# A change to a kernel

A Trainium2 kernel in raw Bass. Each change is traced through the code before it is run; then its result is given, and at the end why.

## The inputs

From the reference program:

~~~python
kernel_name = 'mk_xattn_ffn_d1_seqx_r8_71bc03'
~~~

The reference program's inputs, by name, type and shape:

~~~text
x: float32 [16, 128, 128]
ctx_1024: float32 [16, 128, 128]
L0_xattn_Wq: float32 [8, 64]
L0_xattn_bq: float32 [64]
L0_xattn_Wk: float32 [8, 64]
L0_xattn_bk: float32 [64]
L0_xattn_Wv: float32 [8, 64]
L0_xattn_bv: float32 [64]
L0_xattn_Wo: float32 [1024, 128]
L0_xattn_bo: float32 [128]
L0_ffn_router_w: float32 [128, 8]
L0_ffn_wv: float32 [8, 128, 512]
L0_ffn_sv: float32 [8, 1, 512]
L0_ffn_w: float32 [8, 128, 512]
L0_ffn_s: float32 [8, 1, 512]
L0_ffn_w1: float32 [8, 512, 128]
L0_ffn_s1: float32 [8, 1, 128]
~~~

## The kernel

This version passes the check below. Parts that the changes do not touch are left out, as marked.

~~~python
from contextlib import ExitStack
import concourse.bass as bass
from concourse import mybir
ALU = mybir.AluOpType
ACT = mybir.ActivationFunctionType
AX_X = mybir.AxisListType.X
F32 = mybir.dt.float32
I32 = mybir.dt.int32
U32 = mybir.dt.uint32
F32R = mybir.dt.float32r
P = 128
NT = 16
G = 4
NG = NT // G
H = 16
HD = 8
DK = 64
QW = (HD + 1) * H
E = 8
F = 512
FC = F // P
TOP = 2
ROWW = P + 2
TOKENS = NT * P
REGION = TOKENS + P
TILES = (TOP * TOKENS + E * (P - 1)) // P
SPARE = TOP * G
assert SPARE >= TILES - TOP * TOKENS // P
ROWS = E * REGION + SPARE * P
NOWHERE = 1 << 20
XB = 12
EPS = 1e-5
SCALE = DK ** -0.5
def xattn_moe_kernel(nc, x, ctx, Wq, bq, Wk, bk, Wv, bv, Wo, bo, router_w, wv, sv, w, s, w1, s1, out):
    stack = ExitStack()
    with stack:
        def sb(name, shape, dt=F32):
            return stack.enter_context(nc.sbuf_tensor(name, shape, dt))
        def before_it(name, shape, dt):
            with nc.sbuf_tensor(name, shape, dt) as t:
                return t
        def sem(name):
            return stack.enter_context(nc.semaphore(name))
        bank = [stack.enter_context(nc.psum_tensor(f"bank{i}", [P, 512], F32)) for i in range(8)]
        routed = nc.dram_tensor("routed", [ROWS, ROWW], F32, kind="Internal").ap()
        expert_out = nc.dram_tensor("expert_out", [TOP * TOKENS, P], F32, kind="Internal").ap()
        ident = sb("ident", [P, P])
        ones = sb("ones", [P, P])
        before = sb("before", [P, P])
# ... lines 50 to 52 left out
        pause_dve, pause_act = sb("pause_dve", [P, 2]), sb("pause_act", [P, 1])
# ... lines 54 to 75 left out
        x_sb = sb("x_sb", [P, NT, P])
# ... lines 77 to 83 left out
        xn = sb("xn", [P, 2, P])
        xnT = sb("xnT", [P, 2, P])
# ... lines 86 to 96 left out
        stats2 = sb("stats2", [P, G, 6])
        mv2 = sb("mv2", [P, G, 2])
# ... lines 99 to 166 left out
        ctx_turned = sem("ctx_turned")
        xn_ready, xnT_psum, xnT_ready = sem("xn_ready"), sem("xnT_psum"), sem("xnT_ready")
        q_psum, q_ready, qk_ready = sem("q_psum"), sem("q_ready"), sem("qk_ready")
        s_psum, max_ready, s_shifted = sem("s_psum"), sem("max_ready"), sem("s_shifted")
        p_ready, inv_ready = sem("p_ready"), sem("inv_ready")
        pv_ready, z0_ready, z_ready = sem("pv_ready"), sem("z0_ready"), sem("z_ready")
        zT_psum, zT_ready, o_psum, x2_ready = (sem(n) for n in ("zT_psum", "zT_ready", "o_psum", "x2_ready"))
        sv_ready = sem("sv_ready")
        st2_ready, w1_scaled, g_scaled = sem("st2_ready"), sem("w1_scaled"), sem("g_scaled")
        g_hi_ready, v_hi_ready = sem("g_hi_ready"), sem("v_hi_ready")
        g_lo_ready, v_lo_ready = sem("g_lo_ready"), sem("v_lo_ready")
        mv2_ready, eps2_ready, rstd2_ready, shift2_ready = (
            sem(n) for n in ("mv2_ready", "eps2_ready", "rstd2_ready", "shift2_ready"))
        xn2_ready, carry_ready, meta_ready = sem("xn2_ready"), sem("carry_ready"), sem("meta_ready")
        rows_ready, xn2T_psum, xn2T_ready, logits_psum = (
# ... lines 182 to 189 left out
        y_sent = [sem(f"y_sent{b}") for b in range(XB)]
        xsT_psum, xsT_ready, gate_psum, val_psum = (
            sem(n) for n in ("xsT_psum", "xsT_ready", "gate_psum", "val_psum"))
        act_ready, hid_ready, hidT_psum, hidT_ready = (
            sem(n) for n in ("act_ready", "hid_ready", "hidT_psum", "hidT_ready"))
        xsT_lo_ready = sem("xsT_lo_ready")
        y_psum, yo_ready = sem("y_psum"), sem("yo_ready")
        got_rows = [sem(f"got_rows{g}") for g in range(NG)]
        pair_sum, fin_ready, stored = sem("pair_sum"), sem("fin_ready"), sem("stored")
        POOL_SET = 16
        HALF = E * F // 2
        assert E * F == NT * 2 * P
        AHEAD = 2
        NORM, LOGITS, PLACES = 7, 8, 9
        SENDS = {9: 2, 10: 3, 11: 3}
        assert sum(SENDS.values()) == G * TOP
        def tile_at(g, j, lag):
            t = g * G + (AHEAD + j - lag)
            if isinstance(t, int) and not 0 <= t < NT:
                return None
            return t, (AHEAD + j - lag) % 2
        def group_at(g, j, lag):
            if (AHEAD + j - lag) % G:
                return None
            n = g + (AHEAD + j - lag) // G
            return None if isinstance(n, int) and not 0 <= n < NG else (n,)
        def second_on(t):
            return not isinstance(t, int) or t >= 2
        def first_on(t):
            return not isinstance(t, int) or t >= 1
        def attention_steps(eng, step):
            for g in (-1, 0):
                for j in range(G):
                    step(g, j)
            with eng.Fori(1, NG - 1) as g:
                for j in range(G):
                    step(g, j)
            for g in (NG - 1, NG):
                for j in range(G):
                    step(g, j)
        SENT = 16 * G * TOP
        full = (TILES - 3) // XB
        assert TILES - 3 == full * XB
        def ffn_steps(eng, step):
            for k in range(-3, XB):
                step(0, k)
            with eng.Fori(1, full) as i:
                for k in range(XB):
                    step(i, k)
            for k in range(3):
                step(full, k)
        def ffn_tile(i, k, ahead):
            c = 1 + k + ahead
            if isinstance(i, int) and not 0 <= i * XB + c < TILES:
                return None
            return i * XB + c, c, i
        def uses(i, c):
            return i + (c // XB + 1)
        with nc.Block() as block:
            @block.sync
            def _(sp):
                for g in range(NG):
                    at = slice(g * G, g * G + G)
                    sp.dma_start(x_sb[:, at, :], x.rearrange("t p d -> p t d")[:, at, :]).then_inc(ld_x[g], 16)
                    sp.dma_start(ctx_sb[:, at, :], ctx.rearrange("t p d -> p t d")[:, at, :]).then_inc(ld_ctx[g], 16)
                sp.wait_ge(ld_ctx[NG - 1], 16)
# ... lines 256 to 269 left out
                def load(i, c):
                    if not (isinstance(i, int) and i == 0):
                        sp.wait_ge(y_sent[c], 16 * i)
                    r0 = sp.value_load(row_off[0:1, bass.ds(i * XB + c, 1)], min_val=0, max_val=ROWS - P)
                    sp.dma_start(xs[:, c, :], routed[bass.ds(r0, P), :]).then_inc(xs_loaded[c], 16)
# ... lines 275 to 289 left out
                for g in range(NG):
                    at = slice(G * g, G * g + G)
                    sp.wait_ge(fin_ready, g + 1)
                    sp.dma_start(out_rows[:, at, :], x_sb[:, at, :]).then_inc(stored, 16)
                sp.wait_ge(stored, 16 * NG)
            @block.gpsimd
            def _(pool):
                last_row, last_dest = pool.to_reg(ROWS - 1), pool.to_reg(TOP * TOKENS - 1)
                steps = [0]
                def built(ins):
                    steps[0] += 1
                    ins.then_inc(pool_set, 1)
                    pool.wait_ge(pool_set, steps[0])
# ... lines 303 to 323 left out
                built(pool.iota(tile_no[:, :, :], pattern=[[1, TILES], [0, E]], base=0, channel_multiplier=0,
                                allow_small_or_imprecise_dtypes=True))
                built(pool.memset(pad_rows[:, :], 0.0))
                built(pool.iota(pad_rows[:, P:P + 1].bitcast(I32), pattern=[[0, 1]], base=NOWHERE, channel_multiplier=0))
                assert steps[0] == POOL_SET
                assert 16 * SPARE == SENT and SPARE == 2 * G
                def spare_tile(n):
                    r0 = E * REGION + n * P
                    pool.dma_start(routed[r0:r0 + P, :], pad_rows[:, :]).then_inc(scattered, 16)
# ... lines 333 to 338 left out
                def step(g, j):
                    if a := tile_at(g, j, 1):
                        t, b = a
                        if isinstance(t, int) and t == 0:
                            pool.wait_ge(ctx_turned, NG)
                        pool.wait_ge(p_ready, t + 1)
                        if second_on(t):
                            pool.wait_ge(z0_ready, t - 1)
                        pool.tensor_tensor(
                            pv[:, b, :, :].rearrange("p (h i) g -> p h i g", h=H),
                            probs[:, b, :, :].unsqueeze(2).to_broadcast([P, H, HD, H]),
                            ctx_ig[:, t, :, :].unsqueeze(1).to_broadcast([P, H, HD, H]), ALU.mult).then_inc(pv_ready, 1)
                    a = group_at(g, j, NORM - 1)
                    if last := group_at(g, j, NORM - 2):
                        a = last if last[0] == NG - 1 else a
                    if a and (a == last or a[0] < NG - 1):
                        n, = a
                        pool.wait_ge(mv2_ready, n * G + G)
                        pool.tensor_tensor(vtmp2[:, :], mv2[:, :, 1], eps[:, 0:G], ALU.add).then_inc(eps2_ready, 1)
                        pool.wait_ge(eps2_ready, n + 1)
                        pool.tensor_tensor(rstd2[:, :], vtmp2[:, :], minus_half[:, 0:G], ALU.pow).then_inc(rstd2_ready, 1)
                    if isinstance(g, int) and g <= 0:
                        spare_tile((g + 1) * G + j)
                    sent = 0
                    for lag, many in SENDS.items():
                        if a := group_at(g, j, lag):
                            n, = a
                            if sent == 0:
                                pool.wait_ge(rows_ready, (n + 2) * TOP)
                                pool.wait_ge(meta_ready, (n + 1) * 2)
                                pool.wait_ge(pos_ready, n + 2)
                            for m in range(sent, sent + many):
                                pool.indirect_dma_start(
                                    out=routed[:, :],
                                    out_offset=bass.IndirectOffsetOnAxis(ap=pos[:, m % TOP, m // TOP:m // TOP + 1], axis=0),
                                    in_=rows[:, m // TOP, m % TOP, :], in_offset=None,
                                    bounds_check=last_row).then_inc(scattered, 16)
                        sent += many
                for t in range(-AHEAD, NT + max(SENDS)):
                    step((t - AHEAD) // G, (t - AHEAD) % G)
                for t in range(TILES):
                    pool.wait_ge(yo_ready, t + 1)
# ... lines 381 to 386 left out
            def _(act):
# ... lines 388 to 399 left out
                def turn(g):
                    at = slice(g * G, g * G + G)
                    act.wait_ge(ld_ctx[g], 16)
                    nc.scalar.copy(ctx_ig[:, at, :, :],
                                   ctx_sb[:, at, :].rearrange("p t (h i) -> p t i h", h=H)).then_inc(ctx_turned, 1)
                turn(0)
                def step(g, j):
                    if a := tile_at(g, j, -2):
                        t, b = a
                        if isinstance(t, int) and t % G == 0:
                            act.wait_ge(ln1_shift, t // G + 1)
                        if second_on(t):
                            act.wait_ge(xnT_psum, t - 1)
                        nc.scalar.activation(xn[:, b, :], x_sb[:, t, :], ACT.Identity, scale=rstd[:, bass.ds(t, 1)],
                                             bias=shift[:, bass.ds(t, 1)]).then_inc(xn_ready, 1)
                    if a := tile_at(g, j, -1):
                        t, b = a
                        act.wait_ge(q_psum, t + 1)
                        if second_on(t):
                            act.wait_ge(s_psum, t - 1)
                        nc.scalar.copy(q_sb[:, b, :, :].rearrange("p i h -> p (i h)"), bank[1][:, 0:QW]).then_inc(q_ready, 1)
                    if a := tile_at(g, j, -2):
                        t, b = a
                        act.wait_ge(xnT_psum, t + 1)
                        if second_on(t):
                            act.wait_ge(q_psum, t - 1)
                        nc.scalar.copy(xnT[:, b, :], bank[0][:, 0:P]).then_inc(xnT_ready, 1)
                    if isinstance(g, int) and g == -1 and j > 0:
                        turn(j)
                    if a := tile_at(g, j, 1):
                        t, b = a
                        act.wait_ge(s_shifted, t + 1)
                        if second_on(t):
                            act.wait_ge(z0_ready, t - 1)
                        nc.scalar.activation(probs[:, b, :, :], shifted[:, b, :, :], ACT.Exp).then_inc(p_ready, 1)
                    if a := group_at(g, j, NORM):
                        n, = a
                        act.wait_ge(shift2_ready, n + 1)
                        act.wait_ge(rows_ready, (n + 1) * TOP)
                        act.wait_ge(xn2T_psum, n + 1)
                        for m in range(G):
                            t = n * G + m
                            nc.scalar.activation(xn2[:, m, :], x_sb[:, t, :], ACT.Identity, scale=rstd2[:, m:m + 1],
                                                 bias=shift2[:, m:m + 1]).then_inc(xn2_ready, 1)
                    if a := group_at(g, j, LOGITS):
                        n, = a
                        act.wait_ge(logits_shifted, n + 1)
                        nc.scalar.activation(r3[:, :, :], r2[:, :, :], ACT.Exp).then_inc(logits_exp, 1)
                    if isinstance(g, int) and (g, j) in ((-1, 3), (0, 0)):
                        half = slice(0, HALF) if g < 0 else slice(HALF, 2 * HALF)
                        act.wait_ge(g_scaled, 1 if g < 0 else 2)
                        nc.scalar.copy(g_hi[:, half], g_sb[:, half]).then_inc(g_hi_ready, 1)
                    if a := tile_at(g, j, 4):
                        t, b = a
                        if isinstance(t, int) and t == 0:
                            act.wait_ge(ld_w1, 16)
                            act.wait_ge(sv_ready, 1)
                            act.wait_ge(ld_wv, 16)
                            act.wait_ge(g_scaled, 2)
                        for c in range(2):
                            chunk = w1_sb[:, bass.ds((t * 2 + c) * P, P)]
                            nc.scalar.activation(chunk, chunk, ACT.Copy, scale=sv_col[:, bass.ds(t * 2 + c, 1)]).then_inc(w1_scaled, 1)
                        share = bass.ds(t * 2 * P, 2 * P)
                        nc.scalar.copy(v_hi[:, share], v_sb[:, share]).then_inc(v_hi_ready, 1)
                    if a := tile_at(g, j, 2):
                        t, b = a
                        act.wait_ge(zT_psum, t + 1)
                        if second_on(t):
                            act.wait_ge(o_psum, t - 1)
                        nc.scalar.copy(zT[:, b, :], bank[4][:, 0:P]).then_inc(zT_ready, 1)
                    if a := tile_at(g, j, 2):
                        t, b = a
                        act.wait_ge(o_psum, t + 1)
                        nc.scalar.copy(x_sb[:, t, :], bank[5][:, 0:P]).then_inc(x2_ready, 1)
                    if a := group_at(g, j, NORM):
                        n, = a
                        act.wait_ge(xn2T_psum, n + 2)
                        act.wait_ge(logits_psum, n + 1)
                        nc.scalar.copy(xn2T[:, :, :].rearrange("p t n -> p (t n)"), bank[6][:, :]).then_inc(xn2T_ready, 1)
                    if a := group_at(g, j, PLACES):
                        n, = a
                        act.wait_ge(xn2_ready, n * G + G)
                        act.wait_ge(scattered, (n + 1) * SENT)
                        for k in range(TOP):
                            nc.scalar.copy(rows[:, :, k, 0:P], xn2[:, :, :]).then_inc(rows_ready, 1)
                        nc.scalar.copy(rows_i[:, :, :, P], dest[:, bass.ds(n * G, G), :]).then_inc(meta_ready, 1)
                        act.wait_ge(gates_ready, n + 1)
                        nc.scalar.copy(rows[:, :, :, P + 1], gates[:, :, :]).then_inc(meta_ready, 1)
                attention_steps(act, step)
                nc.scalar.activation(pause_act[:, :], eps[:, 0:1], ACT.Gelu_apprx_tanh)
# ... lines 490 to 493 left out
                def ffn(i, k):
                    if a := ffn_tile(i, k, 2):
                        t, c, _ = a
                        act.wait_ge(xsT_psum, t + 1)
                        if second_on(t):
                            act.wait_ge(val_psum, t - 1)
                        nc.scalar.copy(xsT_hi[:, c % 2, :], bank[0][:, 0:P]).then_inc(xsT_ready, 1)
                    if a := ffn_tile(i, k, 1):
                        t, c, _ = a
                        act.wait_ge(gate_psum, t + 1)
                        if second_on(t):
                            act.wait_ge(hid_ready, t - 1)
                        nc.scalar.activation(act_sb[:, c % 2, :], bank[1 + c % 2][:, :],
                                             ACT.Gelu_apprx_tanh).then_inc(act_ready, 1)
                    if a := ffn_tile(i, k, 0):
                        t, c, _ = a
                        act.wait_ge(hidT_psum, t + 1)
                        if second_on(t):
                            act.wait_ge(y_psum, t - 1)
                        nc.scalar.copy(hidT[:, c % 2, :], bank[5][:, :]).then_inc(hidT_ready, 1)
                ffn_steps(act, ffn)
            @block.tensor
            def _(pe):
                pe.sem_inc(logits_psum, 1)
                pe.sem_inc(xn2T_psum, 1)
                pe.wait_ge(pool_set, 2)
                pe.wait_ge(ld_small, 16 * 6)
                nc.tensor.transpose(bank[0][0:DK, 0:HD + 1], q9[:, :], ident[0:HD + 1, 0:HD + 1])
                nc.tensor.transpose(bank[0][0:DK, 16:17 + HD], k9[:, :], ident[0:HD + 1, 0:HD + 1])
                nc.tensor.transpose(bank[0][:, 32:33 + HD], v9[:, :], ident[0:HD + 1, 0:HD + 1]).then_inc(setup_pe, 1)
                pe.wait_ge(setup_dve, 1)
                nc.tensor.matmul(bank[1][:, 0:HD + 1], qT_rep[:, :, :].rearrange("p h i -> p (h i)"), kT[:, :],
                                 start=True, stop=True)
                nc.tensor.matmul(bank[1][:, 16:17 + HD], bq_rep[:, :], kT[:, :], start=True, stop=True).then_inc(setup_pe, 1)
                pe.wait_ge(setup_dve, 2)
                pe.wait_ge(ld_sv, 16)
                nc.tensor.transpose(bank[6][:, 0:E * FC], sv_rows[:, :], ident[0:E * FC, 0:E * FC])
                pe.wait_ge(ld_wo, 16)
                for c in range(HD):
                    nc.tensor.matmul(bank[4][:, 0:P], wv_diag[:, c * P:c * P + P], wo_sb[:, c, :],
                                     start=(c == 0), stop=(c == HD - 1))
                for c in range(HD):
                    mm = nc.tensor.matmul(bank[5][0:1, 0:P], bv_col[:, :], wo_sb[:, c, :],
                                          start=(c == 0), stop=(c == HD - 1))
                mm.then_inc(setup_pe, 1)
                pe.wait_ge(setup_dve, 4)
                def step(g, j):
                    if a := tile_at(g, j, -1):
                        t, b = a
                        pe.wait_ge(xnT_ready, t + 1)
                        if first_on(t):
                            pe.wait_ge(q_ready, t)
                        nc.tensor.matmul(bank[1][:, 0:QW], xnT[:, b, :], q_proj[:, :, :].rearrange("p i h -> p (i h)"),
                                         start=True, stop=False)
                        nc.tensor.matmul(bank[1][:, 0:QW], ident[:, :], q_bias[:, :, :].rearrange("p i h -> p (i h)"),
                                         start=False, stop=True).then_inc(q_psum, 1)
                    if a := tile_at(g, j, -2):
                        t, b = a
                        pe.wait_ge(xn_ready, t + 1)
                        if first_on(t):
                            pe.wait_ge(xnT_ready, t)
                        nc.tensor.transpose(bank[0][:, 0:P], xn[:, b, :], ident[:, :]).then_inc(xnT_psum, 1)
                    if a := group_at(g, j, LOGITS):
                        n, = a
                        pe.wait_ge(xn2T_ready, n + 2)
                        pe.wait_ge(pos_ready, n + 1)
                        for m in range(G):
                            mm = nc.tensor.matmul(bank[7][:, m * E:m * E + E], xn2T[:, m, :], router[:, :],
                                                  start=True, stop=True)
                        mm.then_inc(logits_psum, 1)
                    if a := tile_at(g, j, 0):
                        t, b = a
                        pe.wait_ge(qk_ready, t + 1)
                        if second_on(t):
                            pe.wait_ge(s_shifted, t - 1)
                        nc.tensor.matmul(bank[2 + b][:, 0:H * H], ident[:, :],
                                         q_sb[:, b, HD, :].unsqueeze(2).to_broadcast([P, H, H]), start=True, stop=False)
                        for i in range(HD):
                            mm = nc.tensor.matmul(bank[2 + b][:, 0:H * H], ident[:, :], qk[:, b, i, :],
                                                  start=False, stop=(i == HD - 1))
                        mm.then_inc(s_psum, 1)
                    if a := group_at(g, j, LOGITS):
                        n, = a
                        pe.wait_ge(picked_ready, n + 1)
                        rank = bank[7][:, 64:64 + G * E]
                        flat = picked[:, :, :].rearrange("p t e -> p (t e)")
                        nc.tensor.matmul(rank, before[:, :], flat, start=True, stop=False)
                        for m in range(1, G):
                            nc.tensor.matmul(rank[:, m * E:], ones[:, :], flat[:, 0:(G - m) * E], start=False, stop=False)
                        nc.tensor.matmul(rank, ones[:, :], carry[:, :].unsqueeze(1).to_broadcast([P, G, E]),
                                         start=False, stop=True).then_inc(rank_psum, 1)
                    if a := tile_at(g, j, 2):
                        t, b = a
                        if isinstance(t, int) and t == 0:
                            pe.wait_ge(sv_ready, 1)
                        pe.wait_ge(z_ready, t + 1)
                        if first_on(t):
                            pe.wait_ge(zT_ready, t)
                        nc.tensor.transpose(bank[4][:, 0:P], z[:, b, :], ident[:, :]).then_inc(zT_psum, 1)
                    if a := tile_at(g, j, 2):
                        t, b = a
                        pe.wait_ge(zT_ready, t + 1)
                        if first_on(t):
                            pe.wait_ge(x2_ready, t)
                        nc.tensor.matmul(bank[5][:, 0:P], zT[:, b, :], o_proj[:, :], start=True, stop=False)
                        nc.tensor.matmul(bank[5][:, 0:P], ones[0:1, :], out_bias[:, :], start=False, stop=False)
                        nc.tensor.matmul(bank[5][:, 0:P], ident[:, :], x_sb[:, t, :], start=False, stop=True).then_inc(o_psum, 1)
                    if a := group_at(g, j, NORM):
                        n, = a
                        pe.wait_ge(xn2T_ready, n + 1)
                        for m in range(G):
                            pe.wait_ge(xn2_ready, n * G + (m + 1))
                            mm = nc.tensor.transpose(bank[6][:, m * P:m * P + P], xn2[:, m, :], ident[:, :])
                        mm.then_inc(xn2T_psum, 1)
                pe.wait_ge(ld_router, 16)
                attention_steps(pe, step)
                pe.wait_ge(carry_ready, NG)
                nc.tensor.matmul(bank[6][:, 0:E], ones[:, :], carry[:, :], start=True, stop=True).then_inc(counts_psum, 1)
                pe.wait_ge(table_ready, 1)
                pe.wait_ge(g_lo_ready, 2)
                pe.wait_ge(v_lo_ready, 1)
                pe.wait_ge(w1_scaled, E * FC)
                def ffn(i, k):
                    if a := ffn_tile(i, k, 2):
                        t, c, r = a
                        pe.wait_ge(xs_loaded[c % XB], uses(r, c) * 16)
                        if first_on(t):
                            pe.wait_ge(xsT_lo_ready, t)
                        nc.tensor.transpose(bank[0][:, 0:P], xs[:, c % XB, 0:P], ident[:, :]).then_inc(xsT_psum, 1)
                    if a := ffn_tile(i, k, 1):
                        t, c, _ = a
                        off = pe.value_load(w_off[0:1, bass.ds(t, 1)], min_val=0, max_val=(E - 1) * F)
                        at = bass.ds(off, F)
                        pe.wait_ge(xsT_lo_ready, t + 1)
                        if second_on(t):
                            pe.wait_ge(hid_ready, t - 1)
                        for psum, hi, lo, ready in ((bank[1 + c % 2], g_hi, g_lo, gate_psum),
                                                    (bank[3 + c % 2], v_hi, v_lo, val_psum)):
                            nc.tensor.matmul(psum[:, :], xsT_hi[:, c % 2, :], hi[:, at], start=True, stop=False)
                            nc.tensor.matmul(psum[:, :], xsT_hi[:, c % 2, :], lo[:, at], start=False, stop=False)
                            nc.tensor.matmul(psum[:, :], xsT_lo[:, c % 2, :], hi[:, at], start=False, stop=True).then_inc(ready, 1)
                    if a := ffn_tile(i, k, -1):
                        t, c, _ = a
                        off = pe.value_load(w_off[0:1, bass.ds(t, 1)], min_val=0, max_val=(E - 1) * F)
                        pe.wait_ge(hidT_ready, t + 1)
                        if first_on(t):
                            pe.wait_ge(yo_ready, t)
                        for n in range(FC):
                            mm = nc.tensor.matmul(bank[6][:, 0:P], hidT[:, c % 2, n * P:n * P + P],
                                                  w1_sb[:, bass.ds(off + n * P, P)], start=(n == 0), stop=(n == FC - 1))
                        mm.then_inc(y_psum, 1)
                    if a := ffn_tile(i, k, 0):
                        t, c, _ = a
                        pe.wait_ge(hid_ready, t + 1)
                        if first_on(t):
                            pe.wait_ge(hidT_ready, t)
                        for n in range(FC):
                            mm = nc.tensor.transpose(bank[5][:, n * P:n * P + P], hid[:, c % 2, n * P:n * P + P], ident[:, :])
                        mm.then_inc(hidT_psum, 1)
                ffn_steps(pe, ffn)
            @block.vector
            def _(dve):
                v = nc.vector
                chain = [0]
                def small(ins):
                    chain[0] += 1
                    ins.then_inc(setup_step, 1)
                    dve.wait_ge(setup_step, chain[0])
# ... lines 662 to 676 left out
                def statistics(g):
                    dve.wait_ge(ld_x[g], 16)
                    for t in range(g * G, g * G + G):
                        v.bn_stats(stats[:, t, :], x_sb[:, t, :]).then_inc(ln1_stats, 1)
                    for t in range(g * G, g * G + G):
                        dve.wait_ge(ln1_stats, t + 1)
                        v.bn_aggr(mv[:, t, :], stats[:, t, :]).then_inc(ln1_mv, 1)
                def shifts(g):
                    at = slice(g * G, g * G + G)
                    dve.wait_ge(ln1_rstd, g + 1)
                    dve.wait_ge(ln1_mv, g * G + G)
                    v.scalar_tensor_tensor(shift[:, at], mv[:, at, 0], -1.0, rstd[:, at], ALU.mult, ALU.mult).then_inc(ln1_shift, 1)
# ... lines 689 to 700 left out
                    shifts(g)
                def output_projection():
                    dve.wait_ge(setup_pe, 3)
                    dve.wait_ge(ld_bo, 16)
                    v.tensor_tensor(out_bias[:, :], bank[5][0:1, 0:P], bo_row[:, :], ALU.add)
                    v.tensor_copy(o_proj[:, :], bank[4][:, 0:P])
                    v.tensor_copy(sv_col[:, :], bank[6][:, 0:E * FC]).then_inc(sv_ready, 1)
                CHAIN = 13
                def step(g, j):
                    def wide(x):
                        return x.unsqueeze(2).to_broadcast
                    def normalised():
                        if a := tile_at(g, j, 2):
                            t, b = a
                            dve.wait_ge(pv_ready, t + 1)
                            v.tensor_reduce(z0[:, b, :], sums_in[:, b, :, :], AX_X, ALU.add).then_inc(z0_ready, 1)
                            dve.wait_ge(z0_ready, t + 1)
                            v.reciprocal(rowinv[:, b, :], z0[:, b, P:P + H]).then_inc(inv_ready, 1)
                            dve.wait_ge(inv_ready, t + 1)
                            if second_on(t):
                                dve.wait_ge(zT_psum, t - 1)
                            v.tensor_tensor(z[:, b, :].rearrange("p (h i) -> p h i", h=H),
                                            z0[:, b, 0:P].rearrange("p (h i) -> p h i", h=H),
                                            rowinv[:, b, :].unsqueeze(2).to_broadcast([P, H, HD]), ALU.mult).then_inc(z_ready, 1)
                    if a := tile_at(g, j, 0):
                        t, b = a
                        if isinstance(t, int) and t in (0, G):
                            dve.wait_ge(ctx_turned, 1 if t == 0 else NG)
                        dve.wait_ge(q_ready, t + 1)
                        if second_on(t):
                            dve.wait_ge(s_psum, t - 1)
                        v.tensor_tensor(qk[:, b, :, :].rearrange("p i (h g) -> p i h g", h=H),
                                        q_sb[:, b, 0:HD, :].unsqueeze(3).to_broadcast([P, HD, H, H]),
                                        ctx_ig[:, t, :, :].unsqueeze(2).to_broadcast([P, HD, H, H]),
                                        ALU.mult).then_inc(qk_ready, 1)
                    if a := tile_at(g, j, 1):
                        t, b = a
                        if isinstance(t, int) and t == 0:
                            dve.wait_ge(ld_wg, 16)
                            dve.wait_ge(ld_gs, 16)
                            for half in (slice(0, HALF), slice(HALF, 2 * HALF)):
                                v.tensor_tensor(g_sb[:, half], g_sb[:, half], g_scale[:, half], ALU.mult).then_inc(g_scaled, 1)
                        dve.wait_ge(s_psum, t + 1)
                        scores = bank[2 + b][:, 0:H * H].rearrange("p (h g) -> p h g", h=H)
                        v.tensor_reduce(neg_max[:, b, :], scores, AX_X, ALU.max, negate=True).then_inc(max_ready, 1)
                    else:
                        normalised()
                    if a := tile_at(g, j, 3):
                        t, b = a
                        dve.wait_ge(x2_ready, t + 1)
                        m = (AHEAD + j - 3) % G
                        v.bn_stats(stats2[:, m, :], x_sb[:, t, :]).then_inc(st2_ready, 1)
                    if a := tile_at(g, j, 1):
                        t, b = a
                        dve.wait_ge(max_ready, t + 1)
                        if second_on(t):
                            dve.wait_ge(p_ready, t - 1)
                        v.tensor_tensor(shifted[:, b, :, :], scores,
                                        neg_max[:, b, :].unsqueeze(2).to_broadcast([P, H, H]), ALU.add).then_inc(s_shifted, 1)
                        if isinstance(t, int) and t == 0:
                            output_projection()
                        if isinstance(t, int) and t in (1, 2):
                            half = slice((t - 1) * HALF, t * HALF)
                            dve.wait_ge(g_hi_ready, t)
                            v.tensor_tensor(g_lo[:, half], g_sb[:, half], g_hi[:, half], ALU.subtract).then_inc(g_lo_ready, 1)
                    if a := group_at(g, j, NORM):
                        n, = a
                        dve.wait_ge(rstd2_ready, n + 1)
                        v.scalar_tensor_tensor(shift2[:, :], mv2[:, :, 0], -1.0, rstd2[:, :],
                                               ALU.mult, ALU.mult).then_inc(shift2_ready, 1)
                        dve.wait_ge(shift2_ready, n + 1)
                    if a := tile_at(g, j, 3):
                        t, b = a
                        m = (AHEAD + j - 3) % G
                        dve.wait_ge(st2_ready, t + 1)
                        v.memset(pause_dve[:, 0:1], 0.0)
                        v.bn_aggr(mv2[:, m, :], stats2[:, m, :]).then_inc(mv2_ready, 1)
                    if a := group_at(g, j, LOGITS):
                        n, = a
                        logits = bank[7][:, 0:G * E].rearrange("p (t e) -> p t e", t=G)
                        dve.wait_ge(logits_psum, n + 2)
                        v.memset(pause_dve[:, 1:2], 0.0)
                        for m in range(G):
                            v.max(top8[:, m, :], logits[:, m, :]).then_inc(route_step, 1)
                        dve.wait_ge(route_step, n * CHAIN + 4)
                        v.tensor_tensor(r2[:, :, 0:E], logits, wide(top8[:, :, 0])([P, G, E]), ALU.subtract)
                        v.tensor_tensor(r2[:, :, E:], top8[:, :, 0:TOP], wide(top8[:, :, 0])([P, G, TOP]),
                                        ALU.subtract).then_inc(logits_shifted, 1)
                        for m in range(G):
# ... lines 790 to 795 left out
                        v.tensor_tensor(picked[:, :, :], pick[:, 0, :, :], pick[:, 1, :, :], ALU.add).then_inc(picked_ready, 1)
                    if a := group_at(g, j, PLACES):
                        n, = a
                        dve.wait_ge(scattered, (n + 1) * SENT)
# ... lines 800 to 805 left out
                        v.tensor_tensor(slot[:, :, :], rank, region0[:, :, :], ALU.add).then_inc(route_step, 1)
                        dve.wait_ge(route_step, n * CHAIN + 10)
                        v.tensor_tensor(slot_of[:, :, :, :], pick[:, :, :, :],
                                        slot[:, :, :].unsqueeze(1).to_broadcast([P, TOP, G, E]), ALU.mult).then_inc(route_step, 1)
                        v.reciprocal(r_inv[:, :], r_sum[:, :]).then_inc(route_step, 1)
                        v.tensor_tensor(carry[:, :], carry[:, :], group_sum[:, :], ALU.add).then_inc(carry_ready, 1)
                        dve.wait_ge(route_step, n * CHAIN + 12)
                        v.tensor_reduce(place[:, :, :], slot_of[:, :, :, :], AX_X, ALU.add).then_inc(route_step, 1)
                        v.tensor_tensor(gates[:, :, :], r3[:, :, E:], wide(r_inv[:, :])([P, G, TOP]), ALU.mult).then_inc(gates_ready, 1)
                        dve.wait_ge(route_step, n * CHAIN + 13)
                        v.tensor_copy(pos[:, :, :], place[:, :, :]).then_inc(pos_ready, 1)
                        dve.wait_ge(carry_ready, n + 1)
                    if tile_at(g, j, 1):
                        normalised()
                attention_steps(dve, step)
                tab = [0]
                def table(ins):
                    tab[0] += 1
                    ins.then_inc(table_step, 1)
                    dve.wait_ge(table_step, tab[0])
                dve.wait_ge(counts_psum, 1)
                counts = bank[6][:, 0:E]
                table(v.tensor_tensor(pad_off[:, :], counts, region0[:, 0, :], ALU.add))
                table(v.tensor_tensor(over[:, :, :], counts.unsqueeze(2).to_broadcast([P, E, NT]), tile_edges[:, :, :], ALU.is_gt))
                table(v.tensor_reduce(n_tiles[:, :], over[:, :, :], AX_X, ALU.add))
# ... lines 831 to 845 left out
                def ffn(i, k):
                    if a := ffn_tile(i, k, 2):
                        t, c, _ = a
                        dve.wait_ge(xsT_ready, t + 1)
                        if second_on(t):
                            dve.wait_ge(val_psum, t - 1)
                        v.tensor_tensor(xsT_lo[:, c % 2, :], bank[0][:, 0:P], xsT_hi[:, c % 2, :],
                                        ALU.subtract).then_inc(xsT_lo_ready, 1)
                    if a := ffn_tile(i, k, 1):
                        t, c, _ = a
                        dve.wait_ge(val_psum, t + 1)
                        dve.wait_ge(act_ready, t + 1)
                        if second_on(t):
                            dve.wait_ge(hidT_psum, t - 1)
                        v.tensor_tensor(hid[:, c % 2, :], bank[3 + c % 2][:, :], act_sb[:, c % 2, :],
# ... lines 861 to 868 left out
                for g in range(NG):
# ... lines 870 to 873 left out
                    dve.wait_ge(pair_sum, g + 1)
                    at = x_sb[:, G * g:G * g + G, :]
                    v.tensor_tensor(at, at, part, ALU.add).then_inc(fin_ready, 1)
_INS = ['x', 'ctx_1024', 'L0_xattn_Wq', 'L0_xattn_bq', 'L0_xattn_Wk', 'L0_xattn_bk', 'L0_xattn_Wv', 'L0_xattn_bv',
        'L0_xattn_Wo', 'L0_xattn_bo', 'L0_ffn_router_w', 'L0_ffn_wv', 'L0_ffn_sv', 'L0_ffn_w', 'L0_ffn_s',
        'L0_ffn_w1', 'L0_ffn_s1']
_OUTS = [((16, 128, 128), 'float32')]
def kernel(**inputs):
# ... lines 882 to 887 left out
    for name in _INS:
        a = _np.ascontiguousarray(inputs[name])
        arrays[f"in_{name}_dram"] = a
        args.append(nc.dram_tensor(f"in_{name}_dram", a.shape, _mybir.dt.from_np(a.dtype), kind="ExternalInput").ap())
    for i, (shape, dtype) in enumerate(_OUTS):
        dt = _mybir.dt.from_np(_np.dtype(dtype))
        args.append(nc.dram_tensor(f"out_{i}_dram", shape, dt, kind="ExternalOutput").ap())
# ... lines 895 to 899 left out
~~~

## The check

Each version is built for the chip and then run in the instruction-level simulator with its race detector on. The run must end, and the outputs must be finite and agree with the reference within bounds. A version can fail by a data race, a semaphore race, a deadlock, NaN or inf, wrong values, a read of memory that it has not written, or a refusal by the build. The simulator fills memory that was never written with NaN and refuses most reads of bytes that still belong to an earlier tile. The race detector takes semaphore waits and drains, with what follows from them, as order. Queue order serves between TensorE's matmuls and transposes, except in the row-tile case below; on another engine it does not order a compute instruction's write after an earlier compute instruction's read, whatever the distance. It also counts as data races, when nothing orders them, two engines on one PSUM bank and 32-partition quadrant, reads included; two matmuls from different row tiles of one tiling mode into one bank and quadrant; and two Pool instructions in which different Q7 cores both read or both write the same 16 partitions, the cores being counted from each operand's start partition. A wait on an engine's compute instruction covers its earlier compute instructions. Most reads of SBUF or PSUM bytes last written under another tensor's name are refused, padding included.

## Change 1, to the kernel above

~~~diff
--- before.py
+++ after.py
@@ -199,6 +199,7 @@
         POOL_SET = 16
         HALF = E * F // 2
         assert E * F == NT * 2 * P
+        KEEP = 5
         AHEAD = 2
         NORM, LOGITS, PLACES = 7, 8, 9
         SENDS = {9: 2, 10: 3, 11: 3}
@@ -418,12 +419,6 @@
                         if second_on(t):
                             act.wait_ge(s_psum, t - 1)
                         nc.scalar.copy(q_sb[:, b, :, :].rearrange("p i h -> p (i h)"), bank[1][:, 0:QW]).then_inc(q_ready, 1)
-                    if a := tile_at(g, j, -2):
-                        t, b = a
-                        act.wait_ge(xnT_psum, t + 1)
-                        if second_on(t):
-                            act.wait_ge(q_psum, t - 1)
-                        nc.scalar.copy(xnT[:, b, :], bank[0][:, 0:P]).then_inc(xnT_ready, 1)
                     if isinstance(g, int) and g == -1 and j > 0:
                         turn(j)
                     if a := tile_at(g, j, 1):
@@ -461,6 +456,12 @@
                             nc.scalar.activation(chunk, chunk, ACT.Copy, scale=sv_col[:, bass.ds(t * 2 + c, 1)]).then_inc(w1_scaled, 1)
                         share = bass.ds(t * 2 * P, 2 * P)
                         nc.scalar.copy(v_hi[:, share], v_sb[:, share]).then_inc(v_hi_ready, 1)
+                    if a := tile_at(g, j, -2):
+                        t, b = a
+                        act.wait_ge(xnT_psum, t + 1)
+                        if second_on(t):
+                            act.wait_ge(q_psum, t - 1)
+                        nc.scalar.copy(xnT[:, b, :], bank[0][:, 0:P]).then_inc(xnT_ready, 1)
                     if a := tile_at(g, j, 2):
                         t, b = a
                         act.wait_ge(zT_psum, t + 1)
@@ -537,6 +538,9 @@
                                           start=(c == 0), stop=(c == HD - 1))
                 mm.then_inc(setup_pe, 1)
                 pe.wait_ge(setup_dve, 4)
+                def keep_busy(n):
+                    for _ in range(n):
+                        nc.tensor.matmul(bank[4][:, 2 * P:3 * P], ident[:, :], ident[:, :], start=True, stop=True)
                 def step(g, j):
                     if a := tile_at(g, j, -1):
                         t, b = a
@@ -547,12 +551,10 @@
                                          start=True, stop=False)
                         nc.tensor.matmul(bank[1][:, 0:QW], ident[:, :], q_bias[:, :, :].rearrange("p i h -> p (i h)"),
                                          start=False, stop=True).then_inc(q_psum, 1)
-                    if a := tile_at(g, j, -2):
-                        t, b = a
-                        pe.wait_ge(xn_ready, t + 1)
-                        if first_on(t):
-                            pe.wait_ge(xnT_ready, t)
-                        nc.tensor.transpose(bank[0][:, 0:P], xn[:, b, :], ident[:, :]).then_inc(xnT_psum, 1)
+                    if tile_at(g, j, 0) and tile_at(g, j, 2):
+                        if isinstance(g, int) and (g, j) == (0, 0):
+                            pe.wait_ge(sv_ready, 1)
+                        keep_busy(KEEP)
                     if a := group_at(g, j, LOGITS):
                         n, = a
                         pe.wait_ge(xn2T_ready, n + 2)
@@ -572,6 +574,12 @@
                             mm = nc.tensor.matmul(bank[2 + b][:, 0:H * H], ident[:, :], qk[:, b, i, :],
                                                   start=False, stop=(i == HD - 1))
                         mm.then_inc(s_psum, 1)
+                    if a := tile_at(g, j, -2):
+                        t, b = a
+                        pe.wait_ge(xn_ready, t + 1)
+                        if first_on(t):
+                            pe.wait_ge(xnT_ready, t)
+                        nc.tensor.transpose(bank[0][:, 0:P], xn[:, b, :], ident[:, :]).then_inc(xnT_psum, 1)
                     if a := group_at(g, j, LOGITS):
                         n, = a
                         pe.wait_ge(picked_ready, n + 1)
@@ -584,8 +592,6 @@
                                          start=False, stop=True).then_inc(rank_psum, 1)
                     if a := tile_at(g, j, 2):
                         t, b = a
-                        if isinstance(t, int) and t == 0:
-                            pe.wait_ge(sv_ready, 1)
                         pe.wait_ge(z_ready, t + 1)
                         if first_on(t):
                             pe.wait_ge(zT_ready, t)
@@ -710,12 +716,27 @@
                     def wide(x):
                         return x.unsqueeze(2).to_broadcast
                     def normalised():
-                        if a := tile_at(g, j, 2):
-                            t, b = a
+                        out_of, stats_of = tile_at(g, j, 2), tile_at(g, j, 3)
+                        m = (AHEAD + j - 3) % G
+                        if out_of:
+                            t, b = out_of
                             dve.wait_ge(pv_ready, t + 1)
                             v.tensor_reduce(z0[:, b, :], sums_in[:, b, :, :], AX_X, ALU.add).then_inc(z0_ready, 1)
+                        if stats_of:
+                            t, b = stats_of
+                            dve.wait_ge(x2_ready, t + 1)
+                            v.bn_stats(stats2[:, m, :], x_sb[:, t, :]).then_inc(st2_ready, 1)
+                        if out_of:
+                            t, b = out_of
                             dve.wait_ge(z0_ready, t + 1)
                             v.reciprocal(rowinv[:, b, :], z0[:, b, P:P + H]).then_inc(inv_ready, 1)
+                        if stats_of:
+                            t, b = stats_of
+                            dve.wait_ge(st2_ready, t + 1)
+                            v.memset(pause_dve[:, 0:1], 0.0)
+                            v.bn_aggr(mv2[:, m, :], stats2[:, m, :]).then_inc(mv2_ready, 1)
+                        if out_of:
+                            t, b = out_of
                             dve.wait_ge(inv_ready, t + 1)
                             if second_on(t):
                                 dve.wait_ge(zT_psum, t - 1)
@@ -743,13 +764,8 @@
                         dve.wait_ge(s_psum, t + 1)
                         scores = bank[2 + b][:, 0:H * H].rearrange("p (h g) -> p h g", h=H)
                         v.tensor_reduce(neg_max[:, b, :], scores, AX_X, ALU.max, negate=True).then_inc(max_ready, 1)
-                    else:
+                    elif not group_at(g, j, NORM):
                         normalised()
-                    if a := tile_at(g, j, 3):
-                        t, b = a
-                        dve.wait_ge(x2_ready, t + 1)
-                        m = (AHEAD + j - 3) % G
-                        v.bn_stats(stats2[:, m, :], x_sb[:, t, :]).then_inc(st2_ready, 1)
                     if a := tile_at(g, j, 1):
                         t, b = a
                         dve.wait_ge(max_ready, t + 1)
@@ -769,12 +785,6 @@
                         v.scalar_tensor_tensor(shift2[:, :], mv2[:, :, 0], -1.0, rstd2[:, :],
                                                ALU.mult, ALU.mult).then_inc(shift2_ready, 1)
                         dve.wait_ge(shift2_ready, n + 1)
-                    if a := tile_at(g, j, 3):
-                        t, b = a
-                        m = (AHEAD + j - 3) % G
-                        dve.wait_ge(st2_ready, t + 1)
-                        v.memset(pause_dve[:, 0:1], 0.0)
-                        v.bn_aggr(mv2[:, m, :], stats2[:, m, :]).then_inc(mv2_ready, 1)
                     if a := group_at(g, j, LOGITS):
                         n, = a
                         logits = bank[7][:, 0:G * E].rearrange("p (t e) -> p t e", t=G)
@@ -815,7 +825,7 @@
                         dve.wait_ge(route_step, n * CHAIN + 13)
                         v.tensor_copy(pos[:, :, :], place[:, :, :]).then_inc(pos_ready, 1)
                         dve.wait_ge(carry_ready, n + 1)
-                    if tile_at(g, j, 1):
+                    if tile_at(g, j, 1) or group_at(g, j, NORM):
                         normalised()
                 attention_steps(dve, step)
                 tab = [0]
~~~

### Trace

Step 1. The hunks in order.
- `KEEP = 5`: a constant.
- ACT: the `xnT` copy (bank 0 to `xnT`, waits `xnT_psum`, `q_psum`, increments `xnT_ready`) moves from after the `q_sb` copy to just before the `zT` copy.
- PE: `keep_busy(n)` is added, writing `bank[4][:, 2*P:3*P]` from `ident`.
- PE: the `xn` transpose into bank 0 moves behind the score matmuls, and its old place holds `keep_busy(KEEP)`. The wait on `sv_ready` moves there from the lag 2 block.
- DVE: `bn_stats` and `bn_aggr` of lag 3 move into `normalised()`, touching `stats2`, `mv2`, `st2_ready`, `mv2_ready`, `pause_dve`. `normalised()` is now called at the end of a NORM step too.

Step 2. Numbering. Let s = 4g + j + 2, so `tile_at` at lag L gives tile s − L. s runs from −2 to 21. NORM for group n is at s = 4n+7, LOGITS at 4n+8, PLACES at 4n+9.

Step 3. Does `keep_busy` write bank 4 while another engine reads it? It runs for tiles s and s−2 both in range, so s = 2 to 15. Readers of bank 4 in this phase are DVE's `v.tensor_copy(o_proj[:, :], bank[4][:, 0:P])` and ACT's `zT` copy.
- At s = 2 PE first runs `pe.wait_ge(sv_ready, 1)`. That increment sits on the `sv_col` copy, later on DVE than the `o_proj` copy, so the wait covers both that read and the `out_bias` read of bank 5.
- At s = 3 the last ACT read is `zT` of tile 0. PE at s = 2 ran `pe.wait_ge(zT_ready, t + 1)` = 1 before the bank 5 matmuls, and `keep_busy` follows in program order.
- In the loop, at s = 8, the last read was tile 5, and PE at s = 7 waited for `zT_ready` 6. At s = 15 it is tile 12, waited as 13.
- The next ACT read waits for `zT_psum`, incremented by a transpose issued after `keep_busy`; matmuls complete in program order.
The bank is PE's alone while those matmuls run.

Step 4. Are the operands legal, and can the extra `start=True` spoil an accumulation? The matmul is fp32, 128 by 128 by 128, with 128 columns at byte 1024 of a 2 KiB bank. The Trainium skill says a first matmul clears the written bits of its bank and quadrants. The only other use of bank 4 here is a transpose at columns 0 to 127, which carries no partial sum across `keep_busy`; the setup accumulation ended earlier. `ident` was already awaited by `pe.wait_ge(pool_set, 2)` before its setup use. Columns 256 to 383 are never read in attention. All operands span 128 rows, so no row-tile change inside bank 4. In `ffn`, bank 4 is written afresh with `start=True`.

Step 5. Does the earlier wait for `sv_ready` close a cycle? It precedes PE's scores of tile 2. DVE issues `output_projection()` at s = 1 after `shifted` of tile 0, which needs `s_psum` 1 (PE s = 0), `q_ready` 2 (ACT s = 0) and loads. None needs PE at s = 2.

Step 6. Do the moved `xn` transpose and `xnT` copy make a cycle? PE at step s: the projection of tile s+1 needs `xnT_ready` s+2, from ACT step s−1. Scores of tile s need `qk_ready` s+1, the first DVE work of step s, which needs `q_ready` s+1 from ACT step s−1. The transpose of tile s+2 needs `xn_ready` s+3, the first ACT work of step s.
ACT ahead of its copy now needs `s_shifted` s (DVE step s, fed by PE step s−1), at NORM `shift2_ready`, at LOGITS `logits_shifted`. The last needs `logits_psum` from PE step s, issued before the scores and fed by `xn2T_ready` of ACT step s−1. At s = 1, `g_scaled` 1 comes from DVE after `q_ready` 2, which ACT gave at s = 0. At s = 4 the weight scaling waits for loads, `sv_ready` and `g_scaled`, all earlier. Every edge points to an earlier place.

Step 7. Are bank 0 and the two-slot buffers still ordered? The transpose of tile t waits for `xnT_ready` t, so bank 0 was read out. ACT overwrites `xn` only after `xnT_psum` t−1, and `xnT` only after `q_psum` t−1. All waits travelled with their blocks.

Step 8. Is `normalised()` called exactly once a step? With tile s−1 valid the `elif` is skipped and the end call runs. With no such tile and no NORM, the middle call runs only. With no such tile and NORM (s = 19) only the end call runs, with nothing in range. s = 17 handles output tile 15 and statistics tile 14, and s = 18 handles statistics tile 15. All 16 tiles pass.

Step 9. Can `bn_aggr` overwrite `mv2` too early? At s = 7 tile 4 goes to m = (2+1−3)%4 = 0, while group 0 is read by Pool's add and DVE's `shift2`. The NORM block precedes the end call, waiting for `rstd2_ready` 1 (Pool had awaited `eps2_ready`) and `shift2_ready` 1. Both readers are done. `stats2` slot 0 is rewritten there also; Pool's add had awaited `mv2_ready` 4, so the old `bn_aggr` read is covered through `rstd2_ready`. Slots 1 to 3 at s = 8 to 10 come later.

Step 10. Does moving the statistics lose an indirect order for `rstd2` and `shift2`? Pool writes `rstd2` of group n after `mv2_ready` 4n+4, given by DVE at step 4n+6 after its wait for `x2_ready` 4n+4. ACT's copy of tile 4n+3 is at its step 4n+5, behind the `xn2` reads of group n−1 at 4n+3. The same wait protects `shift2` at 4n+7.

Step 11. Same-engine hazards inside `normalised()`. `z0` of tile t overwrites what the multiply of t−2 read; DVE already waited for `z0_ready` t, posted behind that multiply. Reads of `z0`, `stats2`, `rowinv` each follow `z0_ready`, `st2_ready`, `inv_ready`. `neg_max` is covered by the wait on `max_ready`.

Step 12. Liveness of later `mv2_ready`. Pool at 4n+6 issues `pv` before waiting; DVE's end call there needs only `pv` of tile 4n+4, from Pool step 4n+5, ahead of that step's sends. The last group waits at Pool s = 17 for `mv2_ready` 16 from DVE s = 18. Before it, DVE at s = 17 needs `scattered` 3·128, whose sends ended at Pool s = 15, and `x2_ready` 16 comes from ACT s = 17 ahead of its PLACES copies. No cycle.

Step 13. Some routing and setup lines of DVE are left out; their printed neighbours keep their waits and order, and no guess is made about them. No fault was found. The riskiest new access is the bank 4 write of `keep_busy` against ACT's `zT` read, closed by `pe.wait_ge(zT_ready, t + 1)` of the step before, and against DVE's `o_proj` read, closed by `sv_ready` at s = 2. The forecast is a pass.

Verdict before the run: it passes the check (chance of passing: 91 in 100).

### Result

The version passed the check.

## Why change 1 passed

A near version failed with a data race:

~~~text
PsumBankConflict: PSUM bank conflict (core 0): PE WRITE(bank4) and the earlier DVE READ(bank4) both use PSUM bank 4, partitions 0-31, and nothing orders them: the earlier instruction is DVE instruction #54 and engine PE is only synchronized with DVE instructions through #52.
Prior Instruction I-4469 : DVE TensorCopy out=[dt.float32@o_proj_set:[[128, 128], [1, 128]]] in=[dt.float32@bank4_set:[[512, 128], [1, 128]]] 
Current Instruction I-1857 :  PE Matmult out=[dt.float32@bank4_set+256:[[512, 128], [1, 128]]] in=[dt.float32@ident_set:[[128, 128], [1, 128]], dt.float32@ident_set:[[128, 128], [1, 128]]] start_tensor_calc=True stop_tensor_calc=True tile_size=(128, 128) tile_position=(0, 0) 
~~~

From that version to this one:

~~~diff
--- before.py
+++ after.py
@@ -200,4 +200,5 @@
         HALF = E * F // 2
         assert E * F == NT * 2 * P
+        KEEP = 5
         AHEAD = 2
         NORM, LOGITS, PLACES = 7, 8, 9
@@ -552,5 +553,7 @@
                                          start=False, stop=True).then_inc(q_psum, 1)
                     if tile_at(g, j, 0) and tile_at(g, j, 2):
-                        keep_busy(5)
+                        if isinstance(g, int) and (g, j) == (0, 0):
+                            pe.wait_ge(sv_ready, 1)
+                        keep_busy(KEEP)
                     if a := group_at(g, j, LOGITS):
                         n, = a
@@ -590,6 +593,4 @@
                     if a := tile_at(g, j, 2):
                         t, b = a
-                        if isinstance(t, int) and t == 0:
-                            pe.wait_ge(sv_ready, 1)
                         pe.wait_ge(z_ready, t + 1)
                         if first_on(t):
~~~

The place easiest to break is the new write `nc.tensor.matmul(bank[4][:, 2 * P:3 * P], ...)`. `keep_busy` first runs at `(g, j) == (0, 0)`, the step of score tile 2. DVE issues `output_projection()` one step earlier, and its `v.tensor_copy(o_proj[:, :], bank[4][:, 0:P])` reads bank 4. Different columns do not help: the check, and the Trainium skill's page on PSUM, forbid two engines on one bank and quadrant at once, reads included.

The line that keeps it right is `pe.wait_ge(sv_ready, 1)` before `keep_busy(KEEP)`. `sv_ready` is incremented by the `sv_col` copy, issued on DVE after the `o_proj` copy, and by the check's rule a wait on an engine's compute instruction covers its earlier compute instructions.

The near version kept that wait in the lag 2 block, behind `keep_busy(5)` in the same step. Its message names the pair: PE I-1857 writing `bank4_set+256`, and DVE I-4469, instruction #54, reading `bank4_set` into `o_proj_set`, with PE synchronized only through #52. Likely #52 is the `shifted` write of tile 0, reached through ACT's `s_shifted` wait and the later `xnT_ready`. `KEEP = 5` changes no count. Later trips are closed by `pe.wait_ge(zT_ready, t + 1)` in the step before.

On a chip. No chip run of this version is shown, and a pass in the simulator leaves that open.

The trace in hindsight. The forecast was right. Step 3 decided it: the moved `sv_ready` wait orders the `o_proj` read before the first `keep_busy`, and `zT_ready` orders ACT's reads for the later steps. The near run bears out the first of these.

Step 12 is false in "DVE's end call there needs only `pv` of tile 4n+4". Before `mv2_ready` 4n+4 it waits for `pv_ready` 4n+5 and also `x2_ready` 4n+4, besides DVE's own semaphores; its multiply may also wait for `zT_psum`. The `x2_ready` increment comes from ACT step 4n+5, so no cycle appears, and the pass settles liveness in the simulator. Step 13 notes left-out DVE routing and setup lines and rests no claim on them.

To carry over. When filler matmuls are added to a PSUM bank that another engine has just evacuated, check that a wait covering that read precedes the first filler in TensorE program order, even when the columns are disjoint.
